# A change to a kernel

A Trainium2 kernel in raw Bass. Each change is traced through the code before it is run; then its result is given, and at the end why.

## The inputs

From the reference program:

~~~python
kernel_name = 'mk_vit_tower_d1_tok_img256_r4_06f017'
~~~

The reference program's inputs, by name, type and shape:

~~~text
x: float32 [32, 3, 64, 64]
L0_tok_W: float32 [64, 768]
L0_tok_b: float32 [64]
L0_attn_ln_g: float32 [64]
L0_attn_ln_b: float32 [64]
L0_attn_w_qkv: float32 [64, 768]
L0_attn_w_out: float32 [256, 64]
L0_attn_b_out: float32 [64]
L0_attn_res_kernel: float32 [8, 1, 33, 1]
L0_ffn_Wg: float32 [64, 8]
L0_ffn_bg: float32 [8]
L0_ffn_W1: float32 [8, 64, 128]
L0_ffn_b1: float32 [8, 128]
L0_ffn_W2: float32 [8, 128, 64]
L0_ffn_b2: float32 [8, 64]
~~~

## The kernel

This version passes the check below. Parts that the changes do not touch are left out, as marked.

~~~python
from contextlib import ExitStack
import numpy as np
import concourse.bass as bass
from concourse import mybir
F32 = mybir.dt.float32
BF16 = mybir.dt.bfloat16
F16 = mybir.dt.float16
ALU = mybir.AluOpType
ACT = mybir.ActivationFunctionType
AX = mybir.AxisListType.X
IMAGES = 32
TOKENS = 16
PADS = 112
ROWS = TOKENS + 1
PER_TILE = 7
TILES = -(-IMAGES // PER_TILE)
D = 64
HEADS = 8
DH = 32
CHUNKS = 6
EXPERTS = 8
# ... lines 22 to 24 left out
BLOCKS = [min(PER_TILE, IMAGES - PER_TILE * t) for t in range(TILES)]
R = [ROWS * n for n in BLOCKS]
OFF = [ROWS * PER_TILE * t for t in range(TILES)]
RMAX = R[0]
ALL_ROWS = ROWS * IMAGES
C = HEADS * ROWS
WIDE = 128
S = 256.0
FAR = float(2.0 ** 100)
SHIFT = 7.0 / 4.0
UNITS = [11.0 / 8.0, -27.0 / 16.0, 51.0 / -64.0 + SHIFT * 27.0 / 8.0, -51.0 / 64.0, -51.0 / 64.0 - 4.0 * SHIFT]
# ... lines 36 to 38 left out
CST = dict(ident=128, blocks=RMAX, wcol=ROWS, wsym=ROWS, eye=ROWS, selw=PER_TILE,
           before=EXPERTS * EXPERTS, farl=RMAX, farr=RMAX)
def starts(widths):
    out, at = {}, 0
# ... lines 43 to 46 left out
def vit_layer(nc, x_in, p128_in, p65_in, p119_in, b2_in, cst_in, out):
    with ExitStack() as ctx:
        def sb(name, shape, dt=F32):
            return ctx.enter_context(nc.sbuf_tensor(name, shape, dt))
        def sem(name):
            return ctx.enter_context(nc.semaphore(name))
        x_sb = sb("x_sb", [128, CHUNKS * ALL_ROWS])
        col128, n128 = starts(P128)
        col65, n65 = starts(P65)
        col119, n119 = starts(P119)
        colc, nc_ = starts(CST)
        p128 = sb("p128", [128, n128])
        p65 = sb("p65", [128, n65])
        p119 = sb("p119", [RMAX, n119])
# ... lines 61 to 64 left out
        def v65(name, rows=D):
            return p65[0:rows, col65[name][0]:col65[name][1]]
        def v119(name):
            return p119[:, col119[name][0]:col119[name][1]]
        def const(name, rows=128):
            return cst[0:rows, colc[name][0]:colc[name][1]]
        tokw = v128("tokw").rearrange("p (c e) -> p c e", c=CHUNKS)
        wvT = v128("wvT").rearrange("p (c e) -> p c e", c=2)
        woutbd = v128("woutbd").rearrange("p (c n) -> p c n", c=2)
        w2 = v128("w2").rearrange("p (e d) -> p e d", e=EXPERTS)
        wqk = v65("wqk", 128).rearrange("p (c m) -> p c m", c=4)
        toep = v119("toep").rearrange("p (h c) -> p h c", h=HEADS)
        ident = const("ident")
# ... lines 78 to 82 left out
        moments = sb("moments", [RMAX, TILES, 2])
        powarg = sb("powarg", [RMAX, TILES, 2])
        rstd = sb("rstd", [RMAX, TILES, 2])
# ... lines 86 to 96 stand in the diff
        e = sb("e", [RMAX, 2, HEADS, ROWS])
        z = sb("z", [RMAX, 2, HEADS])
        rz = sb("rz", [RMAX, 2, HEADS])
# ... lines 100 to 106 left out
        bd = sb("bd", [RMAX, TILES, 2, HEADS, WIDE], F16)
        qbd = sb("qbd", [RMAX, TILES, 2, HEADS, WIDE], F16)
        aT16 = sb("aT16", [RMAX, TILES, 2, HEADS, ROWS], F16)
        a16 = sb("a16", [RMAX, TILES, 2, HEADS, ROWS], F16)
        x16 = sb("x16", [RMAX, TILES, 2, HEADS, ROWS], F16)
        q16 = sb("q16", [RMAX, TILES, 2, HEADS, ROWS], F16)
        times = sb("times", [128, 3, 128], F16)
        units = sb("units", [RMAX, len(UNITS), HEADS + 2, ROWS], F16)
        blocks16 = sb("blocks16", [RMAX, RMAX], F16)
        unit16 = sb("unit16", [RMAX, ROWS], F16)
        xm = sb("xm", [RMAX, TILES, HEADS, ROWS])
# ... lines 118 to 124 stand in the diff
        wlast = sb("wlast", [2 * D, PAIR])
        zT = sb("zT", [128, TILES, RMAX])
        gate = sb("gate", [RMAX, EXPERTS])
# ... lines 128 to 135 left out
        ffnT = sb("ffnT", [2 * D, 2, RMAX])
        attT = sb("attT", [2 * D, 2, RMAX])
        twice = sb("twice", [2 * D, D])
# ... lines 139 to 150 stand in the diff
        def B_ATT(t): return 2 + t % 2
        def B_FFN(t): return 3 if t == TILES - 1 else 0
        AT_TURNED = 128
# ... lines 154 to 165 stand in the diff
        q_made, x_made = sem("q_made"), sem("x_made")
        mix_done, att_done, zt_done, gate_done = (sem(n) for n in ("mix_done", "att_done", "zt_done", "gate_done"))
        mix_half = sem("mix_half")
        up_done, pickT_done, pickb_done, ffn_done = (sem(n) for n in (
            "up_done", "pickT_done", "pickb_done", "ffn_done"))
        ffnT_done, ffnT_ready, attT_done, attT_ready = (sem(n) for n in (
            "ffnT_done", "ffnT_ready", "attT_done", "attT_ready"))
        dve_step = sem("dve_step")
        setup_done, choose_step, units_ready = sem("setup_done"), sem("choose_step"), sem("units_ready")
        times_ready, twice_ready, onehot_ready = sem("times_ready"), sem("twice_ready"), sem("onehot_ready")
        emb_read, arg_ready, xc_ready = sem("emb_read"), sem("arg_ready"), sem("xc_ready")
        k_ready, score_ready, score_read = sem("k_ready"), sem("score_ready"), sem("score_read")
        a_ready, abd_ready = sem("a_ready"), sem("abd_ready")
        peak_ready, peak1_ready = sem("peak_ready"), sem("peak1_ready")
        ah_ready = sem("ah_ready")
        abd_act_ready = sem("abd_act_ready")
        al_ready = sem("al_ready")
        xh_ready, xl_ready, xbd_ready, xbd_act_ready = (sem(n) for n in (
            "xh_ready", "xl_ready", "xbd_ready", "xbd_act_ready"))
        qh_ready, ql_ready, qbd_ready, qbd_act_ready = (sem(n) for n in (
            "qh_ready", "ql_ready", "qbd_ready", "qbd_act_ready"))
        scale_ready = sem("scale_ready")
        mix_ready, mixbd_ready, mixbd_act_ready = sem("mix_ready"), sem("mixbd_ready"), sem("mixbd_act_ready")
        h2_read, arg2_ready, zn_ready = sem("h2_read"), sem("arg2_ready"), sem("zn_ready")
        gate_read, pick_ready, pickT_ready, hidm_ready, res_ready = (sem(n) for n in (
            "gate_read", "pick_ready", "pickT_ready", "hidm_ready", "res_ready"))
        wvo_ready, xnT_ready, qk_ready, v_ready, e_ready = (sem(n) for n in (
            "wvo_ready", "xnT_ready", "qk_ready", "v_ready", "e_ready"))
        cols_ready, gram_read, at_ready = sem("cols_ready"), sem("gram_read"), sem("at_ready")
        zT_ready, hid_ready = sem("zT_ready"), sem("hid_ready")
        pool_setup, rstd_ready, rstd2_ready, base_ready, base_step = (sem(n) for n in (
            "pool_setup", "rstd_ready", "rstd2_ready", "base_ready", "base_step"))
        def x_tile(t, c):
            at = CHUNKS * OFF[t] + c * R[t]
# ... lines 200 to 202 left out
        def mask(t, heads=HEADS):
            m = const("blocks", R[t])[:, 0:R[t]].rearrange("p (g c) -> p g c", c=ROWS)
            return m[:, None, :, :].broadcast_to([R[t], heads, BLOCKS[t], ROWS])
        def spread(engine_tt, dst, src, t, n):
            r = slice(0, R[t])
            shape = [R[t], 2 * HEADS, n, ROWS]
            m = blocks16[r, 0:n * ROWS].rearrange("p (g c) -> p g c", c=ROWS)
            return engine_tt(
                dst[r, t, :, :, 0:n * ROWS].rearrange("p s h (g c) -> p (s h) g c", c=ROWS),
                src[r, t].rearrange("p s h c -> p (s h) c")[:, :, None, :].broadcast_to(shape),
                m[:, None, :, :].broadcast_to(shape), ALU.mult)
# ... lines 214 to 223 stand in the diff
                 ("zn", zn[:, :, :, D - 1:D], 1.0), ("wz", wz[D:, 0:EXPERTS], 0.0), ("wlast", wlast[:], 0.0),
                 ("qbd", qbd[:, 0:TILES - 1, :, :, RMAX:], 0.0), ("qbd", qbd[:, TILES - 1, :, :, R[-1]:], 0.0)]
        def filled(name):
            return max(n + 1 for n, fill in enumerate(fills) if fill[0] == name)
        @block.sync
        def _(sp):
            sp.dma_start(p128[:, 0:CHUNKS * D], p128_in[:, 0:CHUNKS * D]).then_inc(tokw_loaded, 16)
# ... lines 231 to 237 stand in the diff
            for rows, cols, at in ((0, first, 0), (D, second, EXPERTS)):
                sp.dma_start(wz[rows:rows + D - 1, at:], p65_in[0:D - 1, cols]).then_inc(wz_loaded, 16)
                sp.dma_start(wz[rows + D - 1:rows + D, at:], p65_in[D:D + 1, cols]).then_inc(wz_loaded, 16)
            sp.wait_ge(pool_setup, filled("wlast"))
            for rows, cols, at in ((0, first, 0), (D, second, EXPERTS)):
                sp.dma_start(wlast[rows:rows + D - 1, at:], p65_in[D - 1:D, cols].broadcast_to(
                    [D - 1, cols.stop - cols.start])).then_inc(wz_loaded, 16)
            sp.wait_ge(pool_setup, filled("b2"))
            sp.dma_start(b2[0:EXPERTS, :], b2_in).then_inc(bias_loaded, 16)
            for t in range(TILES):
                sp.wait_ge(res_ready, t + 1)
                sp.dma_start(out[OFF[t]:OFF[t] + R[t], :], res[0:R[t], t, :]).then_inc(stored, 16)
            sp.wait_ge(stored, 16 * TILES)
        @block.gpsimd
        def _(pool):
            def fill(n):
                if n:
                    pool.wait_ge(pool_setup, n)
                nc.gpsimd.memset(fills[n][1], fills[n][2]).then_inc(pool_setup, 1)
# ... lines 257 to 264 left out
            def base_of(t):
                r = slice(0, R[t])
                if t == 0:
                    pool.wait_ge(p119_loaded, 16)
# ... lines 269 to 276 left out
            pool.wait_ge(pool_setup, group_ends[0])
            rstd_of(0)
            for s in range(TILES + 1):
                if s + 1 < len(group_ends):
# ... lines 281 to 283 left out
                    pool.wait_ge(pool_setup, group_ends[s + 1])
# ... lines 285 to 288 left out
            pool.wait_ge(pool_setup, filled("wz"))
            pool.wait_ge(wz_loaded, 6 * 16)
            nc.gpsimd.tensor_tensor(wz[:, :], wz[:, :], wlast[:, :], ALU.subtract).then_inc(wz_ready, 1)
            for t in range(TILES):
                r = slice(0, R[t])
                pool.wait_ge(arg2_ready, t + 1)
                nc.gpsimd.tensor_tensor(rstd[r, t, 0:1], powarg[r, t, 0:1], exponent[r, 0:1],
                                        ALU.pow).then_inc(rstd2_ready, 1)
        @block.scalar
# ... lines 298 to 346 stand in the diff
                        scale=const("blocks", R[t])[:, ROWS * g:ROWS * g + 1])
                return last
            def spread_a(t):
# ... lines 350 to 367 stand in the diff
            for n, factor in enumerate(UNITS):
                nc.scalar.activation(units[:, n, 1:HEADS + 1], const("eye", RMAX)[:, None, :].broadcast_to([RMAX, HEADS, ROWS]),
                                     ACT.Copy, scale=factor * S / 7.5).then_inc(units_ready, 1)
            for n, factor in enumerate((S, -3.5 * S, -3.375 * S)):
                nc.scalar.activation(times[:, n, :], ident, ACT.Copy, scale=factor).then_inc(times_ready, 1)
            for half in range(2):
                rows = slice(D * half, D * half + D)
                nc.scalar.copy(twice[rows, :], ident[rows, rows]).then_inc(twice_ready, 1)
# ... lines 376 to 387 stand in the diff
                    softmax_exp(s - 1)
                if s >= 2:
                    columns_out(s - 2)
# ... lines 391 to 402 stand in the diff
            def first_x(t, count):
                r = slice(0, R[t])
                act.wait_ge(x_made, count)
                nc.scalar.activation(x16[r, t, 0], ps[r, B_ITER(t), AT_SQUARE:AT_SQUARE + C].rearrange("p (h c) -> p h c", c=ROWS),
# ... lines 407 to 413 stand in the diff
                nc.scalar.activation(q16[r, t, 0], ps[r, B_ITER(t), AT_SQUARE:AT_SQUARE + C].rearrange("p (h c) -> p h c", c=ROWS),
# ... lines 415 to 421 stand in the diff
                start_x(t)
                if t >= 1:
                    spread_x(t - 1, t)
# ... lines 425 to 437 left out
            def spread_mix(t):
                r = slice(0, R[t])
                act.wait_ge(mix_ready, t + 1)
                for g in range(BLOCKS[t] - MIX_ACT_BLOCKS[t], BLOCKS[t]):
                    last = nc.scalar.activation(mixbd[r, t, :, ROWS * g:ROWS * g + ROWS], mix[r, t], ACT.Copy,
                                                scale=const("blocks", R[t])[:, ROWS * g:ROWS * g + 1])
                last.then_inc(mixbd_act_ready, 1)
# ... lines 445 to 459 left out
            def gelu(t, half):
                act.wait_ge(up_done, 2 * t + half + 1)
# ... lines 462 to 466 left out
            def pick_out(t):
# ... lines 468 to 471 left out
                src = bank(B_MISC, EXPERTS, R[t])
                nc.scalar.copy(pickTb[0:EXPERTS, p, 0:R[t]], src).then_inc(pickT_ready, 1)
                nc.scalar.copy(pickT[0:EXPERTS, p, 0:R[t]], src).then_inc(pickT_ready, 1)
            def ffnT_out(t):
# ... lines 476 to 479 left out
                nc.scalar.copy(ffnT[:, p, 0:R[t]], bank(B_FFN(t), 2 * D, R[t])).then_inc(ffnT_ready, 1)
            def attT_out(t):
# ... lines 482 to 485 left out
                nc.scalar.copy(attT[:, p, 0:R[t]], bank(B_ATT(t), 2 * D, R[t])).then_inc(attT_ready, 1)
            def z_out(t):
                act.wait_ge(zt_done, t + 1)
                nc.scalar.copy(zT[:, t, 0:R[t]], bank(B_MISC, 2 * D, R[t])).then_inc(zT_ready, 1)
# ... lines 490 to 518 left out
        def _(dve):
            steps = [0]
            def own(instruction):
                steps[0] += 1
                instruction.then_inc(dve_step, 1)
                dve.wait_ge(dve_step, steps[0])
            tt, ts, stt = nc.vector.tensor_tensor, nc.vector.tensor_scalar, nc.vector.scalar_tensor_tensor
            def layernorm_stats(t, src):
                r = slice(0, R[t])
                own(nc.vector.bn_stats(stats[r, t, :], src))
                own(nc.vector.bn_aggr(moments[r, t, :], stats[r, t, :]))
# ... lines 530 to 536 stand in the diff
            def embed(t):
                r = slice(0, R[t])
                if t == 0:
                    dve.wait_ge(tokb_loaded, 16)
                dve.wait_ge(emb_done, t + 1)
                tt(h[r, t, :], bank(B_EMB, R[t], D), v119("tokb")[r, :], ALU.add).then_inc(emb_read, 1)
                dve.wait_ge(emb_read, t + 1)
                layernorm_stats(t, h[r, t, :])
                ts(powarg[r, t, 0:1], moments[r, t, 1:2], EPS, None, ALU.add).then_inc(arg_ready, 1)
                ts(powarg[r, t, 1:2], moments[r, t, 1:2], 1.0 + EPS, EPS * EPS, ALU.mult, ALU.add
                   ).then_inc(arg_ready, 1)
# ... lines 548 to 567 stand in the diff
            def softmax(t):
                r = slice(0, R[t])
                p = t % 2
                wcol = const("wcol", R[t])[:, None, :].broadcast_to([R[t], HEADS, ROWS])
                wsym = const("wsym", R[t])[:, None, :].broadcast_to([R[t], HEADS, ROWS])
                dve.wait_ge(e_ready, t + 1)
                own(tt(e[r, p], e[r, p], wcol, ALU.mult))
                own(nc.vector.tensor_reduce(z[r, p, :], e[r, p], AX, ALU.add))
                own(nc.vector.reciprocal(rz[r, p, :], z[r, p, :]))
                own(tt(e[r, p], e[r, p], rz[r, p, :, None].broadcast_to([R[t], HEADS, ROWS]), ALU.mult))
                tt(a[r, t], e[r, p], wsym, ALU.mult).then_inc(a_ready, 1)
                dve.wait_ge(a_ready, t + 1)
                nc.vector.tensor_copy(a16[r, t, 0], a[r, t]).then_inc(ah_ready, 1)
            def spread_a(t):
                r = slice(0, R[t])
                if t == 0:
                    dve.wait_ge(setup_done, 4)
# ... lines 585 to 591 stand in the diff
                pads = colw[0:rows, t0:t0 + n, :, 0:1].rearrange("p t h c -> p (t h) c")
                own(ts(pads, pads, PADS ** -0.5, None, ALU.mult))
                own(nc.vector.tensor_reduce(peaks[0:rows, t0:t0 + n],
                                            colw[0:rows, t0:t0 + n].rearrange("p t h c -> p t (h c)"),
                                            AX, ALU.max))
# ... lines 597 to 599 left out
            for s in range(TILES + 2):
# ... lines 601 to 608 left out
                if 1 <= s <= TILES:
                    if s == 1:
                        dve.wait_ge(pool_setup, filled("peaks"))
# ... lines 612 to 616 left out
            nc.vector.tensor_reduce(peak[:, :], peaks[:, :], AX, ALU.max).then_inc(peak_ready, 1)
            dve.wait_ge(peakT_done, 1)
            nc.vector.tensor_reduce(peak1[:, :], bank(B_PEAK, 1, PER_TILE), AX, ALU.max).then_inc(peak1_ready, 1)
            dve.wait_ge(peakb_done, 1)
            nc.vector.reciprocal(rscale[:, :], bank(B_PEAK, RMAX, 1)).then_inc(scale_ready, 1)
# ... lines 622 to 626 left out
            def second_x(t, count):
                r = slice(0, R[t])
                dve.wait_ge(xh_ready, count)
                stt(x16[r, t, 1], ps[r, B_ITER(t), AT_SQUARE:AT_SQUARE + C].rearrange("p (h c) -> p h c", c=ROWS), -0.25 / S,
                    x16[r, t, 0], ALU.mult, ALU.subtract).then_inc(xl_ready, 1)
            def spread_x(t, count):
                dve.wait_ge(xl_ready, count)
                spread(tt, bd, x16, t, BLOCKS[t] - ACT_BLOCKS[t]).then_inc(xbd_ready, 1)
            def second_q(t, count):
                r = slice(0, R[t])
                dve.wait_ge(qh_ready, count)
                stt(q16[r, t, 1], ps[r, B_ITER(t), AT_SQUARE:AT_SQUARE + C].rearrange("p (h c) -> p h c", c=ROWS), 1.0 / S,
                    q16[r, t, 0], ALU.mult, ALU.subtract).then_inc(ql_ready, 1)
            def spread_q(t, count):
                dve.wait_ge(ql_ready, count)
                spread(tt, qbd, q16, t, BLOCKS[t] - ACT_BLOCKS[t]).then_inc(qbd_ready, 1)
            dve.wait_ge(scale_ready, 1)
            dve.wait_ge(gram_read, TILES)
# ... lines 645 to 659 left out
                        spread_q(TILES - 1, it * TILES + TILES)
                    else:
                        spread_x(t - 1, it * TILES + (TILES + t))
# ... lines 663 to 669 stand in the diff
                dve.wait_ge(mix_half, t + 1)
                stt(mix[r, t], halves[:, 1], 1.0 / S, mix[r, t], ALU.mult, ALU.add).then_inc(mix_ready, 1)
            def spread_mix(t):
                r, n = slice(0, R[t]), BLOCKS[t] - MIX_ACT_BLOCKS[t]
                shape = [R[t], HEADS, n, ROWS]
                dve.wait_ge(mix_ready, t + 1)
                m = const("blocks", R[t])[:, 0:n * ROWS].rearrange("p (g c) -> p g c", c=ROWS)
                tt(mixbd[r, t, :, 0:n * ROWS].rearrange("p h (g c) -> p h g c", c=ROWS),
                   mix[r, t][:, :, None, :].broadcast_to(shape), m[:, None, :, :].broadcast_to(shape), ALU.mult
# ... lines 679 to 698 left out
            def attention_out(t):
# ... lines 700 to 703 left out
                tt(h2[r, t, :], base[r, t, :], ps[r, B_ATT(t), AT_TURNED:AT_TURNED + D], ALU.add).then_inc(h2_read, 1)
                dve.wait_ge(h2_read, t + 1)
                layernorm_stats(t, h2[r, t, :])
                ts(powarg[r, t, 0:1], moments[r, t, 1:2], EPS, None, ALU.add).then_inc(arg2_ready, 1)
            def normalise_h2(t):
                r = slice(0, R[t])
                if t == 0:
                    dve.wait_ge(pool_setup, filled("zn"))
# ... lines 712 to 739 left out
            def result(t):
                r = slice(0, R[t])
                dve.wait_ge(ffn_done, t + 1)
                tt(res[r, t, :], h2[r, t, :], ps[r, B_FFN(t), AT_TURNED:AT_TURNED + D], ALU.add).then_inc(res_ready, 1)
# ... lines 744 to 780 left out
        def _(pe):
            mm = nc.tensor.matmul
            def parts_product(out, stationary, moving):
                steps = [(stationary[:, i], moving[:, j]) for i in range(stationary.shape[1])
                         for j in range(moving.shape[1])]
                for i, (lhsT, rhs) in enumerate(steps):
                    last = mm(out, lhsT, rhs, start=(i == 0), stop=(i == len(steps) - 1))
                return last
# ... lines 789 to 796 stand in the diff
                if t == 0:
                    pe.wait_ge(tokw_loaded, 16)
# ... lines 799 to 802 left out
                for c in range(CHUNKS):
                    last = mm(bank(B_EMB, R[t], D), x_tile(t, c), tokw[:, c, :],
                              start=(c == 0), stop=(c == CHUNKS - 1))
                last.then_inc(emb_done, 1)
            def turn(t):
# ... lines 808 to 854 stand in the diff
                if t >= 1:
                    pe.wait_ge(cols_ready, t)
                pe.wait_ge(emb_read, min(t + 4, TILES))
                mm(ps[0:BLOCKS[t], B_COLS, AT_COLS:AT_COLS + C], const("selw", R[t])[:, 0:BLOCKS[t]],
                   a[r, t].rearrange("p h c -> p (h c)"), start=True, stop=True).then_inc(cols_done, 1)
                if t == 0:
# ... lines 861 to 886 stand in the diff
                for _ in range(n):
                    mm(bank(b, 128, 3 * 128), times[:, 0, :], times[:, :, :].rearrange("p n c -> p (n c)"),
                       start=True, stop=True)
            def keep_clock_up(n):
                for _ in range(n):
                    mm(bank(B_IDLE, 128, 512), xnT[:, 0:128], xnT[:, 0:512], start=True, stop=True)
            pe.wait_ge(pool_setup, filled("xnT"))
# ... lines 894 to 896 left out
            for s in range(TILES + 2):
# ... lines 898 to 901 left out
                elif s + 1 < TILES:
# ... lines 903 to 906 left out
                    scores(s - 1)
                if s == 1:
# ... lines 909 to 928 stand in the diff
            def times_unit(t, n, parts):
                r = slice(0, R[t])
                for i in range(2):
                    mm(ps[:, B_ITER(t), AT_SQUARE:AT_SQUARE + C], times[r, n, :],
                       parts[r, t, i].rearrange("p h c -> p (h c)"), start=False, stop=False)
            def add_unit(t, n):
                r = slice(0, R[t])
                mm(ps[:, B_ITER(t), 0:C + 2 * ROWS], times[r, 0, :], units[r, n].rearrange("p h c -> p (h c)"),
# ... lines 937 to 939 left out
            def add_square(t, spread_parts, parts):
                r = slice(0, R[t])
                for k in range(HEADS):
                    real = AT_SQUARE + k * ROWS
                    for i in range(2):
                        for j in range(2):
                            out = beside(t, real, AT_SQUARE + C) if j == 0 else beside(t, 0, real)
                            last = mm(out, spread_parts[r, t, i, k, :], parts[r, t, :, k, :],
                                      start=False, stop=(k == HEADS - 1 and i + j == 2))
                return last
            def first_square(t, count, first):
# ... lines 951 to 957 left out
                pe.wait_ge(xbd_act_ready, count)
                add_square(t, bd, x16).then_inc(q_made, 1)
            def second_square(t, count, unit):
# ... lines 961 to 964 left out
                pe.wait_ge(qbd_act_ready, count)
                add_square(t, qbd, q16).then_inc(x_made, 1)
# ... lines 967 to 978 left out
            def mix_of(t):
                r = slice(0, R[t])
                pe.wait_ge(xbd_ready, TILES * ITERS + t + 1)
                pe.wait_ge(xbd_act_ready, TILES * ITERS + t + 1)
# ... lines 983 to 987 left out
                for k in range(HEADS):
                    for i in range(2):
                        last = mm(halves[:, :, k, :], bd[r, t, i, k, :], aT16[r, t, :, k, :],
                                  start=(i == 0), stop=(i == 1))
                last.then_inc(mix_done, 1)
            for t in range(TILES - 1):
                second_square(t, TILES * (ITERS - 1) + t + 1, 4)
            mix_of(0)
            second_square(TILES - 1, TILES * ITERS, 4)
# ... lines 997 to 1002 stand in the diff
                pe.wait_ge(mixbd_act_ready, t + 1)
                if t >= 2:
# ... lines 1005 to 1012 stand in the diff
                if t == 0:
                    pe.wait_ge(twice_ready, 2)
                pe.wait_ge(attT_ready, t + 1)
                mm(ps[0:R[t], B_ATT(t), AT_TURNED:AT_TURNED + D], attT[:, t % 2, 0:R[t]], twice[:, :], start=True, stop=True
                   ).then_inc(att_done, 1)
            def turn_z(t):
# ... lines 1019 to 1021 left out
                nc.tensor.transpose(bank(B_MISC, 2 * D, R[t]), zn[0:R[t], t].rearrange("p s d -> p (s d)"),
                                    ident[0:R[t], 0:R[t]]).then_inc(zt_done, 1)
# ... lines 1024 to 1031 left out
            def up(t):
                if t >= 1:
                    pe.wait_ge(hid_ready, 2 * t)
                for k in range(EXPERTS // 2):
                    hidden = slice(EXPERTS + k * HIDDEN, EXPERTS + (k + 1) * HIDDEN)
                    low = mm(ps[:, B_UP, k * R[t]:(k + 1) * R[t]], wz[0:D, hidden], zT[0:D, t, 0:R[t]],
                             start=True, stop=True)
                    high = mm(ps[:, B_UP + 1, k * R[t]:(k + 1) * R[t]], wz[D:, hidden], zT[D:, t, 0:R[t]],
                              start=True, stop=True)
                low.then_inc(up_done, 1)
                high.then_inc(up_done, 1)
# ... lines 1043 to 1046 left out
            def picks(t):
# ... lines 1048 to 1051 left out
                for half in range(2):
                    if t >= 1:
                        pe.wait_ge(hidm_ready, 2 * (t - 1) + half + 1)
                    for k in range(4):
                        last = mm(ps[:, B_PICK + half, k * R[t]:(k + 1) * R[t]], onehot[:, 4 * half + k, :],
                                  pickTb[:, t % 2, 0:R[t]], start=True, stop=True)
                    last.then_inc(pickb_done, 1)
            def down(t):
# ... lines 1060 to 1065 left out
                low, high = ps[0:D, B_FFN(t), 0:R[t]], ps[D:2 * D, B_FFN(t), 0:R[t]]
                mm(low, b2[:, :], pickT[:, t % 2, 0:R[t]], start=True, stop=False)
                for k in range(0, EXPERTS, 2):
# ... lines 1069 to 1071 left out
                    last = mm(high, w2[:, k + 1, :], hidm[:, t % 2, k + 1, 0:R[t]], start=(k == 0), stop=(k == 6))
# ... lines 1073 to 1111 left out
def shape_constants():
# ... lines 1113 to 1124 left out
    farl, farr = np.zeros((128, RMAX)), np.zeros((128, RMAX))
# ... lines 1126 to 1132 left out
    cols, n = starts(CST)
# ... lines 1134 to 1137 left out
def pack(rows, widths, parts):
    cols, n = starts(widths)
# ... lines 1140 to 1143 left out
def kernel(x, L0_tok_W, L0_tok_b, L0_attn_ln_g, L0_attn_ln_b, L0_attn_w_qkv, L0_attn_w_out, L0_attn_b_out,
# ... lines 1145 to 1151 left out
    rows = np.zeros((CHUNKS, 128, IMAGES, ROWS), np.float32)
    rows[..., 1:] = patches
    rows = rows.reshape(CHUNKS, 128, ALL_ROWS).transpose(1, 0, 2)
# ... lines 1155 to 1158 left out
    toep = np.zeros((PER_TILE, ROWS, HEADS, ROWS), np.float32)
# ... lines 1160 to 1162 left out
    p128 = pack(128, P128, dict(
        tokw=W.T.reshape(CHUNKS, 128, D).transpose(1, 0, 2).reshape(128, -1),
        wvT=w_qkv[:, 2 * HEADS * DH:].T.reshape(2, 128, D).transpose(1, 0, 2).reshape(128, -1),
        woutbd=wout_bd.reshape(2, 128, 4 * D).transpose(1, 0, 2).reshape(128, -1),
        w2=W2.transpose(1, 0, 2).reshape(HIDDEN, -1)))
    p65 = pack(D + 1, P65, dict(
        wqk=w_qkv[:, :2 * HEADS * DH],
        ln=np.stack([g, b], axis=1),
        wg=np.concatenate([Wg, bg[None, :]], axis=0),
        w1=np.concatenate([W1.transpose(1, 0, 2).reshape(D, -1), b1.reshape(1, -1)], axis=0)))
    p119 = pack(RMAX, P119, dict(
        tokb=np.broadcast_to(tok_b, (RMAX, D)), bout=np.broadcast_to(b_out, (RMAX, D)),
        toep=toep.reshape(RMAX, -1)))
# ... lines 1176 to 1184 left out
~~~

## The check

Each version is built for the chip and then run in the instruction-level simulator with its race detector on. The run must end, and the outputs must be finite and agree with the reference within bounds. A version can fail by a data race, a semaphore race, a deadlock, NaN or inf, wrong values, a read of memory that it has not written, or a refusal by the build. The simulator fills memory that was never written with NaN and refuses most reads of bytes that still belong to an earlier tile.

## Change 1, to the kernel above

~~~diff
--- before.py
+++ after.py
@@ -86,11 +86,11 @@
         exponent = sb("exponent", [RMAX, 2])
         zero = sb("zero", [RMAX, HEADS])
         warm = sb("warm", [RMAX, 2])
-        xc = sb("xc", [RMAX, TILES, D])
+        xc = sb("xc", [RMAX, TILES, 2, D])
         xnT = sb("xnT", [128, ALL_ROWS])
         qT = sb("qT", [128, 2, 2, RMAX])
-        kT = sb("kT", [128, 2, 2, 4, RMAX])
-        wvo = sb("wvo", [128, HEADS * D])
+        kT = sb("kT", [128, 2, 2, RMAX])
+        wvo = sb("wvo", [128, HEADS // 2 * D])
         v = sb("v", [RMAX, TILES, HEADS * D])
         score = sb("score", [RMAX, 2, HEADS, ROWS])
         smax = sb("smax", [RMAX, 2, HEADS])
@@ -118,7 +118,7 @@
         mix = sb("mix", [RMAX, TILES, HEADS, ROWS])
         mixbd = sb("mixbd", [RMAX, TILES, HEADS, RMAX])
         farl = sb("farl", [128, RMAX], BF16)
-        farr = sb("farr", [128, 4, RMAX], BF16)
+        farr = sb("farr", [128, 2, RMAX], BF16)
         zn = sb("zn", [RMAX, TILES, 2, D])
         PAIR = EXPERTS + EXPERTS // 2 * HIDDEN
         wz = sb("wz", [2 * D, PAIR])
@@ -139,12 +139,11 @@
         ps = ctx.enter_context(nc.psum_tensor("ps", [128, 8, 512], F32))
         def bank(b, rows, cols):
             return ps[0:rows, b, 0:cols]
-        B_EMB, B_K, B_V = 0, 1, 2
+        B_EMB, B_KQV, AT_Q, AT_V = 0, 1, 128, 256
         B_COLS, AT_COLS = 0, D
         B_SCORE = 3
-        B_XT, B_GRAM, B_Q, AT_Q = 5, 5, 5, 256
-        B_AT = 6
-        B_WVO, B_PEAK, B_IDLE = 6, 0, 7
+        B_TURN, AT_TURN = 7, C
+        B_WVO, B_PEAK, B_IDLE = 7, 0, 7
         def B_ITER(t): return 2 + t
         AT_SQUARE = ROWS
         def B_MIX(t): return (0, 1, 7, 6, 0)[t]
@@ -154,12 +153,13 @@
         B_MISC, B_UP, B_PICK = 1, 4, 6
         x_in_sem = [sem(f"x_loaded{t}") for t in range(TILES)]
         tokw_loaded, wv_loaded, p65_loaded = sem("tokw_loaded"), sem("wv_loaded"), sem("p65_loaded")
+        toep_loaded = sem("toep_loaded")
         p119_loaded, cst_loaded, ffn_loaded = sem("p119_loaded"), sem("cst_loaded"), sem("ffn_loaded")
         bias_loaded, tokb_loaded = sem("bias_loaded"), sem("tokb_loaded")
         wz_loaded, wz_ready = sem("wz_loaded"), sem("wz_ready")
         stored = sem("stored")
-        wvo_done, emb_done, xt_done, k_done, q_done, v_done = (sem(n) for n in (
-            "wvo_done", "emb_done", "xt_done", "k_done", "q_done", "v_done"))
+        wvo_done, emb_done, xt_done, q_done, v_done = (sem(n) for n in (
+            "wvo_done", "emb_done", "xt_done", "q_done", "v_done"))
         score_done, cols_done, gram_done, at_done = (sem(n) for n in (
             "score_done", "cols_done", "gram_done", "at_done"))
         peakT_done, peakb_done = sem("peakT_done"), sem("peakb_done")
@@ -214,10 +214,11 @@
         def by_image(ap):
             return ap.rearrange("p h (g c) -> p h g c", c=ROWS)
         ACT_BLOCKS = [2] * (TILES - 1) + [1]
+        A_ACT_BLOCKS = [3] * (TILES - 1) + [1]
         MIX_ACT_BLOCKS = [3] * (TILES - 1) + [1]
         block = ctx.enter_context(nc.Block())
-        fills = [("exponent", exponent[:], -0.5), ("xnT", xnT[:], 0.0), ("p65", p65[D:, 0:col65["wg"][0]], 0.0),
-                 ("wvo", wvo[D:, :], 0.0), ("units", units[:, :, 0, :], 0.0), ("units", units[:, :, HEADS + 1, :], 0.0), ("kT", kT[:], 0.0),
+        fills = [("exponent", exponent[:], -0.5), ("xnT", xnT[:], 0.0),
+                 ("units", units[:, :, 0, :], 0.0), ("units", units[:, :, HEADS + 1, :], 0.0),
                  ("peaks", peaks[:], 0.0), ("ones1", ones1[:], 1.0 / S), ("zero", zero[:], 0.0),
                  ("bd", bd[:, 0:TILES - 1, :, :, RMAX:], 0.0), ("bd", bd[:, TILES - 1, :, :, R[-1]:], 0.0),
                  ("b2", b2[:], 0.0), ("pickT", pickT[:], 0.0), ("pickTb", pickTb[:], 0.0),
@@ -231,7 +232,11 @@
             for t in range(TILES):
                 cols = slice(CHUNKS * OFF[t], CHUNKS * (OFF[t] + R[t]))
                 sp.dma_start(x_sb[:, cols], x_in[:, cols]).then_inc(x_in_sem[t], 16)
-            sp.dma_start(p119[:, D:], p119_in[:, D:]).then_inc(p119_loaded, 16)
+            toep_at = col119["toep"][0]
+            sp.dma_start(p119[:, D:toep_at], p119_in[:, D:toep_at]).then_inc(p119_loaded, 16)
+            for c in range(2):
+                sp.dma_start(toep[:, c::2, :], p119_in[:, toep_at + 4 * ROWS * c:toep_at + 4 * ROWS * (c + 1)].rearrange(
+                    "p (j n) -> p j n", n=ROWS)).then_inc(toep_loaded, 16)
             sp.dma_start(p128[:, col128["w2"][0]:], p128_in[:, col128["w2"][0]:]).then_inc(ffn_loaded, 16)
             first = slice(col65["wg"][0], col65["w1"][0] + EXPERTS // 2 * HIDDEN)
             second = slice(col65["w1"][0] + EXPERTS // 2 * HIDDEN, n65)
@@ -298,49 +303,45 @@
         def _(act):
             act.dma_start(p119[:, 0:D], p119_in[:, 0:D]).then_inc(tokb_loaded, 16)
             act.dma_start(cst[:, :], cst_in).then_inc(cst_loaded, 16)
-            early = slice(0, col65["w1"][0])
-            act.dma_start(p65[0:D, early], p65_in[0:D, early]).then_inc(p65_loaded, 16)
+            early = slice(0, col65["wg"][0])
+            for half in range(2):
+                act.dma_start(p65[D * half:D * half + D, early], p65_in[0:D, early]).then_inc(p65_loaded, 16)
             wv = slice(col128["wvT"][0], col128["w2"][0])
             act.dma_start(p128[:, wv], p128_in[:, wv]).then_inc(wv_loaded, 16)
-            ln = v65("ln")
+            ln = v65("ln", 128)
             act.wait_ge(pool_setup, filled("exponent"))
             nc.scalar.activation(warm[:, :], exponent[:, :], ACT.Exp)
             def turned(t):
                 if t == 0:
-                    act.wait_ge(p65_loaded, 16)
+                    act.wait_ge(p65_loaded, 32)
                     act.wait_ge(pool_setup, filled("xnT"))
                 act.wait_ge(xt_done, t + 1)
                 cols = slice(OFF[t], OFF[t] + R[t])
                 nc.scalar.activation(
-                    xnT[0:D, cols].rearrange("p (n s) -> p n s", s=ROWS)[:, :, 1:ROWS],
-                    bank(B_XT, D, R[t]).rearrange("p (n s) -> p n s", s=ROWS)[:, :, 1:ROWS],
+                    xnT[:, cols].rearrange("p (n s) -> p n s", s=ROWS)[:, :, 1:ROWS],
+                    bank(B_TURN, 2 * D, R[t]).rearrange("p (n s) -> p n s", s=ROWS)[:, :, 1:ROWS],
                     ACT.Identity, bias=ln[:, 1:2], scale=ln[:, 0:1]).then_inc(xnT_ready, 1)
             def q_k_out(t):
                 p = t % 2
-                if t == 0:
-                    act.wait_ge(pool_setup, filled("kT"))
-                act.wait_ge(k_done, t + 1)
+                act.wait_ge(q_done, t + 1)
+                if t >= 1:
+                    act.wait_ge(v_done, t + 1)
                 if t >= 2:
-                    act.wait_ge(score_done, 2 * (t - 1))
-                for j in range(4):
-                    rows = slice(DH * j, DH * j + DH)
-                    nc.scalar.copy(kT[rows, p, :, j, 0:R[t]],
-                                   bank(B_K, 128, 2 * R[t])[rows].rearrange("p (c n) -> p c n", c=2)
-                                   ).then_inc(qk_ready, 1)
-                act.wait_ge(q_done, t + 1)
-                nc.scalar.activation(qT[:, p, :, 0:R[t]],
-                                     ps[:, B_Q, AT_Q:AT_Q + 2 * R[t]].rearrange("p (c n) -> p c n", c=2),
+                    act.wait_ge(score_done, t - 1)
+                nc.scalar.copy(kT[:, p, :, 0:R[t]], ps[:, B_KQV:B_KQV + 2, 0:R[t]]).then_inc(qk_ready, 1)
+                nc.scalar.activation(qT[:, p, :, 0:R[t]], ps[:, B_KQV:B_KQV + 2, AT_Q:AT_Q + R[t]],
                                      ACT.Copy, scale=DH ** -0.5).then_inc(qk_ready, 1)
             def v_out(t):
                 r = slice(0, R[t])
                 act.wait_ge(v_done, t + 1)
-                nc.scalar.copy(v[r, t, :], bank(B_V, R[t], HEADS * D)).then_inc(v_ready, 1)
+                nc.scalar.copy(v[r, t, :].rearrange("p (g n) -> p g n", g=2), ps[r, B_KQV:B_KQV + 2, AT_V:AT_V + 4 * D]
+                               ).then_inc(v_ready, 1)
             def softmax_exp(t):
                 act.wait_ge(score_ready, t + 1)
                 nc.scalar.activation(e[0:R[t], t % 2], score[0:R[t], t % 2], ACT.Exp).then_inc(e_ready, 1)
-            def spread_last(dst, src, t):
-                r = slice(0, R[t])
-                for g in range(BLOCKS[t] - ACT_BLOCKS[t], BLOCKS[t]):
+            def spread_last(dst, src, t, n):
+                r = slice(0, R[t])
+                for g in range(BLOCKS[t] - n, BLOCKS[t]):
                     last = nc.scalar.activation(
                         dst[r, t, :, :, ROWS * g:ROWS * g + ROWS].rearrange("p s h c -> p (s h) c"),
                         src[r, t].rearrange("p s h c -> p (s h) c"), ACT.Copy,
@@ -350,18 +351,18 @@
                 if t == 0:
                     act.wait_ge(cst_loaded, 16)
                 act.wait_ge(al_ready, t + 1)
-                spread_last(bd, a16, t).then_inc(abd_act_ready, 1)
+                spread_last(bd, a16, t, A_ACT_BLOCKS[t]).then_inc(abd_act_ready, 1)
             def columns_out(t):
                 act.wait_ge(cols_done, t + 1)
                 nc.scalar.copy(colw[0:BLOCKS[t], t], ps[0:BLOCKS[t], B_COLS, AT_COLS:AT_COLS + C].rearrange(
                     "p (h c) -> p h c", c=ROWS)).then_inc(cols_ready, 1)
             def gram_out(t):
                 act.wait_ge(gram_done, t + 1)
-                nc.scalar.copy(xm[0:R[t], t], bank(B_GRAM, R[t], C).rearrange(
+                nc.scalar.copy(xm[0:R[t], t], bank(B_TURN, R[t], C).rearrange(
                     "p (h c) -> p h c", c=ROWS)).then_inc(gram_read, 1)
             def turned_a(t):
                 act.wait_ge(at_done, t + 1)
-                nc.scalar.copy(aT16[0:R[t], t].rearrange("p s h c -> p (s h c)"), bank(B_AT + t % 2, R[t], 2 * C)
+                nc.scalar.copy(aT16[0:R[t], t].rearrange("p s h c -> p (s h c)"), ps[0:R[t], B_TURN, AT_TURN:AT_TURN + 2 * C]
                                ).then_inc(at_ready, 1)
             act.wait_ge(cst_loaded, 16)
             act.wait_ge(pool_setup, filled("units"))
@@ -376,12 +377,13 @@
             nc.scalar.copy(onehot[:, :, :], ident[:, 0:EXPERTS][:, :, None].broadcast_to([128, EXPERTS, HIDDEN])
                            ).then_inc(onehot_ready, 1)
             def wvo_out():
-                act.wait_ge(pool_setup, filled("wvo"))
                 act.wait_ge(wvo_done, 1)
-                nc.scalar.copy(wvo[0:D, :], bank(B_WVO, D, HEADS * D)).then_inc(wvo_ready, 1)
+                nc.scalar.copy(wvo[:, :], bank(B_WVO, 128, 4 * D)).then_inc(wvo_ready, 1)
             for s in range(TILES + 2):
                 if s < TILES:
                     turned(s)
+                if s == 1:
+                    v_out(0)
                 if s >= 2:
                     spread_a(s - 2)
                 if 1 <= s <= TILES:
@@ -391,12 +393,12 @@
                     gram_out(s - 2)
                 if s < TILES:
                     q_k_out(s)
+                if s == 0:
+                    wvo_out()
+                elif s < TILES:
+                    v_out(s)
                 if s >= 2:
                     turned_a(s - 2)
-                if s == 0:
-                    wvo_out()
-                if s < TILES:
-                    v_out(s)
             def start_x(t):
                 r = slice(0, R[t])
                 nc.scalar.activation(x16[r, t, 0], xm[r, t], ACT.Copy, scale=rscale[r, 0:1]).then_inc(xh_ready, 1)
@@ -407,7 +409,7 @@
                                      ACT.Copy, scale=-0.25 / S).then_inc(xh_ready, 1)
             def spread_x(t, count):
                 act.wait_ge(xl_ready, count)
-                spread_last(bd, x16, t).then_inc(xbd_act_ready, 1)
+                spread_last(bd, x16, t, ACT_BLOCKS[t]).then_inc(xbd_act_ready, 1)
             def first_q(t, count):
                 r = slice(0, R[t])
                 act.wait_ge(q_made, count)
@@ -415,7 +417,7 @@
                                      ACT.Copy, scale=1.0 / S).then_inc(qh_ready, 1)
             def spread_q(t, count):
                 act.wait_ge(ql_ready, count)
-                spread_last(qbd, q16, t).then_inc(qbd_act_ready, 1)
+                spread_last(qbd, q16, t, ACT_BLOCKS[t]).then_inc(qbd_act_ready, 1)
             nc.scalar.activation(warm[:, :], exponent[:, :], ACT.Gelu)
             act.wait_ge(scale_ready, 1)
             for t in range(TILES):
@@ -530,7 +532,7 @@
             def masks():
                 dve.wait_ge(cst_loaded, 16)
                 nc.vector.tensor_copy(farl[:, :], const("farl")).then_inc(setup_done, 1)
-                nc.vector.tensor_copy(farr[:, :, :], const("farr")[:, None, :].broadcast_to([128, 4, RMAX])
+                nc.vector.tensor_copy(farr[:, :, :], const("farr")[:, None, :].broadcast_to([128, 2, RMAX])
                                       ).then_inc(setup_done, 1)
                 nc.vector.tensor_copy(blocks16[:, :], const("blocks", RMAX)).then_inc(setup_done, 1)
                 ts(unit16[:, :], const("eye", RMAX), 0.0, None, ALU.is_gt).then_inc(setup_done, 1)
@@ -548,20 +550,19 @@
             def normalise(t):
                 r = slice(0, R[t])
                 dve.wait_ge(rstd_ready, t + 1)
-                ts(xc[r, t, :], h[r, t, :], moments[r, t, 0:1], rstd[r, t, 1:2], ALU.subtract, ALU.mult
+                ts(xc[r, t], h[r, t, None, :].broadcast_to([R[t], 2, D]), moments[r, t, 0:1], rstd[r, t, 1:2], ALU.subtract, ALU.mult
                    ).then_inc(xc_ready, 1)
             def scores_out(t):
                 r = slice(0, R[t])
                 p = t % 2
                 if t >= 2:
                     dve.wait_ge(e_ready, t - 1)
-                for c in range(2):
-                    dve.wait_ge(score_done, 2 * t + c + 1)
-                    nc.vector.tensor_reduce(
-                        score[r, p, 4 * c:4 * c + 4, :],
-                        bank(B_SCORE + c, R[t], 4 * R[t]).rearrange("p (h g c) -> p h c g", h=4, c=ROWS),
-                        AX, ALU.max).then_inc(score_read, 1)
-                dve.wait_ge(score_read, 2 * (t + 1))
+                dve.wait_ge(score_done, t + 1)
+                own(nc.vector.tensor_reduce(
+                    score[r, p],
+                    ps[r, B_SCORE:B_SCORE + 4, :].rearrange("p b (c n) -> p (b c) n", c=2)[:, :, 0:R[t]].rearrange(
+                        "p h (g c) -> p h c g", c=ROWS),
+                    AX, ALU.max))
                 own(nc.vector.tensor_reduce(smax[r, p, :], score[r, p], AX, ALU.max))
                 tt(score[r, p], score[r, p], smax[r, p, :, None].broadcast_to([R[t], HEADS, ROWS]),
                    ALU.subtract).then_inc(score_ready, 1)
@@ -585,7 +586,7 @@
                 dve.wait_ge(ah_ready, t + 1)
                 tt(a16[r, t, 1], a[r, t], a16[r, t, 0], ALU.subtract).then_inc(al_ready, 1)
                 dve.wait_ge(al_ready, t + 1)
-                spread(tt, bd, a16, t, BLOCKS[t] - ACT_BLOCKS[t]).then_inc(abd_ready, 1)
+                spread(tt, bd, a16, t, BLOCKS[t] - A_ACT_BLOCKS[t]).then_inc(abd_ready, 1)
             def column_peaks(tiles, rows):
                 n = len(tiles)
                 t0 = tiles[0]
@@ -663,7 +664,7 @@
             def mix_out(t):
                 r = slice(0, R[t])
                 if t == 0:
-                    dve.wait_ge(p119_loaded, 16)
+                    dve.wait_ge(toep_loaded, 32)
                 dve.wait_ge(mix_done, t + 1)
                 halves = bank(B_MIX(t), R[t], 2 * C).rearrange("p (s h c) -> p s h c", s=2, c=ROWS)
                 stt(mix[r, t], halves[:, 0], 1.0 / S, toep[r], ALU.mult, ALU.add).then_inc(mix_half, 1)
@@ -789,8 +790,7 @@
             def w_v_w_out():
                 pe.wait_ge(wv_loaded, 16)
                 for c in range(2):
-                    last = mm(ps[0:D, B_WVO, c * 4 * D:(c + 1) * 4 * D], wvT[:, c, :], woutbd[:, c, :],
-                              start=True, stop=True)
+                    last = mm(ps[D * c:D * c + D, B_WVO, 0:4 * D], wvT[:, c, :], woutbd[:, c, :], start=True, stop=True)
                 last.then_inc(wvo_done, 1)
             def embed(t):
                 pe.wait_ge(x_in_sem[t], 16)
@@ -808,47 +808,52 @@
                 pe.wait_ge(xc_ready, t + 1)
                 if t == 0:
                     pe.wait_ge(cst_loaded, 16)
+                if t == 1:
+                    pe.wait_ge(wvo_ready, 1)
+                if t >= 3:
+                    pe.wait_ge(gram_read, t - 2)
+                    pe.wait_ge(at_ready, t - 2)
+                nc.tensor.transpose(bank(B_TURN, 2 * D, R[t]), xc[0:R[t], t].rearrange("p s d -> p (s d)"), ident[0:R[t], 0:R[t]]
+                                    ).then_inc(xt_done, 1)
+            def half(g):
+                return slice(D * g, D * g + D)
+            def project_k_q(t):
+                cols = slice(OFF[t], OFF[t] + R[t])
+                pe.wait_ge(xnT_ready, t + 1)
+                if t == 0:
+                    pe.wait_ge(p65_loaded, 32)
                 if t >= 1:
-                    pe.wait_ge(qk_ready, 5 * t)
-                nc.tensor.transpose(bank(B_XT, D, R[t]), xc[0:R[t], t, :], ident[0:R[t], 0:R[t]]
-                                    ).then_inc(xt_done, 1)
-            def project_k_q(t):
-                cols = xnT[:, OFF[t]:OFF[t] + R[t]]
-                pe.wait_ge(xnT_ready, t + 1)
-                if t == 0:
-                    pe.wait_ge(p65_loaded, 16)
-                if t >= 1:
-                    pe.wait_ge(qk_ready, 5 * t)
-                for c in range(2):
-                    last = mm(ps[:, B_K, c * R[t]:(c + 1) * R[t]], wqk[:, 2 + c, :], cols, start=True, stop=True)
-                last.then_inc(k_done, 1)
-                if t >= 2:
-                    pe.wait_ge(gram_read, t - 1)
-                for c in range(2):
-                    at = AT_Q + c * R[t]
-                    last = mm(ps[:, B_Q, at:at + R[t]], wqk[:, c, :], cols, start=True, stop=True)
+                    pe.wait_ge(v_ready, t)
+                for which, at in ((1, 0), (0, AT_Q)):
+                    for c in range(2):
+                        last = mm(ps[:, B_KQV + c, at:at + R[t]], wqk[half(c), 2 * which + c, :], xnT[half(c), cols],
+                                  start=True, stop=True)
                 last.then_inc(q_done, 1)
             def project_v(t):
-                cols = xnT[:, OFF[t]:OFF[t] + R[t]]
-                if t == 0:
-                    pe.wait_ge(pool_setup, filled("wvo"))
+                cols = slice(OFF[t], OFF[t] + R[t])
+                if t == 0:
                     pe.wait_ge(wvo_ready, 1)
-                if t >= 1:
-                    pe.wait_ge(v_ready, t)
-                mm(bank(B_V, R[t], HEADS * D), cols, wvo[:, :], start=True, stop=True).then_inc(v_done, 1)
+                    pe.wait_ge(qk_ready, 2)
+                for g in range(2):
+                    last = mm(ps[0:R[t], B_KQV + g, AT_V:AT_V + 4 * D], xnT[half(g), cols], wvo[half(g), :], start=True, stop=True)
+                last.then_inc(v_done, 1)
             def scores(t):
                 p = t % 2
-                pe.wait_ge(qk_ready, 5 * (t + 1))
+                pe.wait_ge(qk_ready, 2 * (t + 1))
                 if t == 0:
                     pe.wait_ge(setup_done, 2)
+                if t >= 1:
+                    pe.wait_ge(score_ready, t)
+                for j in range(4):
+                    rows = slice(DH * j, DH * j + DH)
+                    out = ps[0:R[t], B_SCORE + j, :].rearrange("p (c n) -> p c n", c=2)[:, :, 0:R[t]]
+                    mm(out, farl[rows, 0:R[t]], farr[rows, :, 0:R[t]], start=True, stop=False)
                 for c in range(2):
-                    if t >= 1:
-                        pe.wait_ge(score_read, 2 * (t - 1) + c + 1)
-                    out = bank(B_SCORE + c, R[t], 4 * R[t])
-                    mm(out.rearrange("p (h n) -> p h n", h=4), farl[:, 0:R[t]], farr[:, :, 0:R[t]],
-                       start=True, stop=False)
-                    mm(out.rearrange("p (h n) -> p h n", h=4), qT[:, p, c, 0:R[t]], kT[:, p, c, :, 0:R[t]],
-                       start=False, stop=True).then_inc(score_done, 1)
+                    for j in range(4):
+                        rows = slice(DH * j, DH * j + DH)
+                        last = mm(ps[0:R[t], B_SCORE + j, 256 * c:256 * c + R[t]], qT[rows, p, c, 0:R[t]], kT[rows, p, c, 0:R[t]],
+                                  start=False, stop=(c == 1))
+                last.then_inc(score_done, 1)
             def gram(t):
                 r = slice(0, R[t])
                 pe.wait_ge(a_ready, t + 1)
@@ -861,26 +866,25 @@
                     pe.wait_ge(pool_setup, filled("bd"))
                 if t >= 1:
                     pe.wait_ge(gram_read, t)
+                    pe.wait_ge(at_ready, t)
                 pe.wait_ge(xnT_ready, min(t + 3, TILES))
-                pe.wait_ge(qk_ready, 5 * min(t + 2, TILES))
                 if t == TILES - 1:
-                    stream(5, B_K)
+                    stream(5, B_KQV)
                 pe.wait_ge(abd_ready, t + 1)
                 pe.wait_ge(abd_act_ready, t + 1)
                 for k in range(HEADS):
-                    last = parts_product(ps[:, B_GRAM, k * ROWS:(k + 1) * ROWS], bd[r, t, :, k],
+                    last = parts_product(ps[:, B_TURN, k * ROWS:(k + 1) * ROWS], bd[r, t, :, k],
                                          a16[r, t, :, k])
                 last.then_inc(gram_done, 1)
             def turn_a(t):
                 r = slice(0, R[t])
                 if t == 0:
                     pe.wait_ge(setup_done, 4)
-                if t >= 2:
-                    pe.wait_ge(at_ready, t - 1)
+                pe.wait_ge(gram_read, t + 1)
                 for part in range(2):
                     for k in range(HEADS):
-                        at = (part * HEADS + k) * ROWS
-                        last = mm(ps[:, B_AT + t % 2, at:at + ROWS], bd[r, t, part, k, :], unit16[r, :],
+                        at = AT_TURN + (part * HEADS + k) * ROWS
+                        last = mm(ps[:, B_TURN, at:at + ROWS], bd[r, t, part, k, :], unit16[r, :],
                                   start=True, stop=True)
                 last.then_inc(at_done, 1)
             def stream(n, b):
@@ -909,20 +913,22 @@
                     project_v(0)
                 if s == TILES + 1:
                     pe.wait_ge(times_ready, 3)
-                    stream(9, B_K)
+                    pe.wait_ge(v_ready, TILES)
+                    stream(9, B_KQV)
                 if s >= 2:
                     gram(s - 2)
-                    turn_a(s - 2)
                 if 1 <= s < TILES:
                     project_k_q(s)
                     project_v(s)
+                if s >= 2:
+                    turn_a(s - 2)
             pe.wait_ge(peak_ready, 1)
             nc.tensor.transpose(bank(B_PEAK, 1, PER_TILE), peak[:, :], ident[0:PER_TILE, 0:PER_TILE]
                                 ).then_inc(peakT_done, 1)
-            stream(3, B_K)
+            stream(3, B_KQV)
             pe.wait_ge(peak1_ready, 1)
             mm(bank(B_PEAK, RMAX, 1), ones1[:, :], peak1[:, :], start=True, stop=True).then_inc(peakb_done, 1)
-            stream(7, B_K)
+            stream(7, B_KQV)
             pe.wait_ge(v_ready, TILES)
             pe.wait_ge(at_ready, TILES)
             pe.wait_ge(pool_setup, filled("qbd"))
@@ -997,6 +1003,9 @@
             mix_of(1)
             mix_of(2)
             stream(3, B_ATT(0))
+            def v_of(t, k):
+                head = HEADS // 2 * (k % 2) + k // 2
+                return v[0:R[t], t, head * D:(head + 1) * D]
             def attention(t):
                 r = slice(0, R[t])
                 pe.wait_ge(mixbd_ready, t + 1)
@@ -1005,8 +1014,8 @@
                     pe.wait_ge(h2_read, t - 1)
                 low, high = ps[0:D, B_ATT(t), 0:R[t]], ps[D:2 * D, B_ATT(t), 0:R[t]]
                 for k in range(0, HEADS, 2):
-                    mm(low, v[r, t, k * D:(k + 1) * D], mixbd[r, t, k, 0:R[t]], start=(k == 0), stop=(k == HEADS - 2))
-                    last = mm(high, v[r, t, (k + 1) * D:(k + 2) * D], mixbd[r, t, k + 1, 0:R[t]],
+                    mm(low, v_of(t, k), mixbd[r, t, k, 0:R[t]], start=(k == 0), stop=(k == HEADS - 2))
+                    last = mm(high, v_of(t, k + 1), mixbd[r, t, k + 1, 0:R[t]],
                               start=(k == 0), stop=(k == HEADS - 2))
                 last.then_inc(attT_done, 1)
             def turn_attention(t):
~~~

### Trace

1. Diff in order.
- `xc` gains an axis of 2; `kT` and `wvo` shrink; `farr` goes from 4 copies to 2.
- K, Q and V share banks 1 and 2 (columns 0, 128, 256). Scores use banks 3 to 6. Turn, gram, turned a, wvo and idle use bank 7.
- New `toep_loaded`; `k_done` goes. `A_ACT_BLOCKS` is 3,3,3,3,1. Fills of p65, wvo and kT go.
- SP splits the p119 load and permutes toep. ACT loads p65 into both halves.
- ACT drains are recounted and reordered; `spread_last` takes `n`.
- DVE: doubled `xc`, one score reduction, fewer a blocks, wait on `toep_loaded`.
- PE: row-tiled projections and scores, new bank 7 waits, `turn_a` moved, streams on `B_KQV`, `v_of`.

2. Head order. Is it permuted consistently? Scores put chunk c, group j in bank 3+j at 256*c. The reduction's `"p b (c n) -> p (b c) n"` gives position k=2j+c, which is head 4c+j. `v_of` gives 4*(k%2)+k//2: k=0 is 0, k=1 is 4, k=7 is 7. `toep[:, c::2, :]` puts source heads 4c..4c+3 at 2j+c. `mixbd[r, t, k]` is by position. `v` is stored as g*256+j*64, i.e. true head times D. All agree. The merged (b c) stride is uniform, 512 = 2*256.

3. Halves. `xc[r, t]` holds the row twice, so the transpose yields 128 partitions with lanes 64 to 127 repeating 0 to 63. `ln` and `wqk` are read on 128 rows; the two DMAs fill both halves for columns before `wg`, and both readers wait for 32. The order of P65 is in lines left out; the old p65 fill ended at the same column and covered wqk's lower half. The `xnT` fill still gives zero pad columns. `wvo` rows 64c..64c+63 come from chunk c, matching `xnT[half(g)]` times `wvo[half(g)]`, which gives heads 4g to 4g+3.

4. PSUM row tiles. The Trainium skill's PSUM page forbids two row tiles in one bank at once. K and Q: half c writes only bank 1+c. V: half g writes bank 1+g. Scores: group j writes only bank 3+j, the far product included. For wvo the two products are column tiles of bank 7 in different quadrants, which that page allows.

5. Score accumulation. The far product has `start=True` over columns 0..118 and 256..374 of bank 3+j, setting those bits; then c=0 and c=1 add with `start=False`. No other start touches that bank meanwhile. K, Q and V starts clear bits only, and none of these products accumulates. Widths fit: 119 under 128, 128+119 under 256, 256+256=512.

6. Banks 1 and 2 in time. t=0: K,Q, then ACT copies (qk_ready 2), then `project_v(0)` waits 2, then `v_out(0)`. t=1: K,Q wait v_ready 1, V follows directly, and ACT waits q_done 2 and v_done 2 before reading. t=4 likewise, with v_ready 4. So ACT never reads beside a PE write. `stream(9, B_KQV)` has v_ready 5 ahead of it, and the stream inside gram(4) comes after that in queue order.

7. Does ACT's order hang? ACT s=1: turned(1), v_out(0), exp(0), q_k_out(1), v_out(1). PE s=1: scores(0), project_v(0), project_k_q(1), project_v(1). `v_out(0)` needs project_v(0), which needs qk_ready 2 and wvo_ready from ACT s=0. exp(0) needs score_ready 1, from scores(0). No cycle. s=2: gram(0), K/Q(2), V(2), turn_a(0) against gram_out(0), q_k_out(2), v_out(2), turned_a(0): matching order.

8. Where does `turn(t)` sit? The loop lines are left out. The old `turn` waited `qk_ready, 5 * t`, which needs project_k_q(t-1); so it cannot precede that call on PE, and for t=3 it is issued after step 2's project_k_q(2). With turn(s) at step s, turn(3) waits gram_read 1 and at_ready 1, both made in step 2. turn(4) waits 2 and 2, made in step 3.

9. Bank 7. gram(s-2) waits `xnT_ready` t+3, covering turn(s)'s read, and gram_read t with at_ready t. turn_a waits gram_read t+1; its columns are 136..407. turn(2) follows project_k_q(1), which waited xnT_ready 2. turn(1) waits wvo_ready 1. Could w_v_w_out and turn(0) overwrite each other? The call is in lines left out. After project_k_q(0), which waits xnT_ready 1, it is safe; ACT's `wvo_out()` after `q_k_out(0)` fits that place, but the print does not settle it. `keep_clock_up` reads xnT, so a call behind turn(0) and ahead of the wait for xnT_ready 1 would race with ACT even before the change; ahead of turn(0) it is safe.

10. Removed fills. Printed users of `filled("wvo")` and `filled("kT")` are removed with them. A use in the unprinted group code would fail at `max`; none is visible. kT is read only over 0:R[t], which the copy writes. Reuse of kT and qT at t=2 waits score_done 1, which is scores(0).

11. bd hand-over. Block 4 of tiles 0 to 3 is now ACT's in the a phase and DVE's in the x phase. DVE's spread_x follows xl_ready, which follows xh_ready from ACT's `start_x`, queued after every spread_a and turned_a. turned_a waited at_done, so turn_a's reads of bd are over. gram waits both halves. For tile 4 the split stays 3 and 1.

12. Score reuse. scores(t) waits score_ready t, set after `own` of the reduction, so banks 3 to 6 have been read. The x phase writes banks 2 to 6 after v_ready 5 and at_ready 5, and at_ready 5 lies behind every score read.

13. Far mask. Group j now contracts only `farl[rows]` and `farr[rows]`, 32 rows. Does every 32-row group hold the full mask? Both arrays are 128 rows and were contracted whole before; the filling lines are left out. If the mask stands in one group only, three banks would go unmasked and values would be wrong. If it is repeated per group, each sum is right, and the old sum was merely four times as far. This stays open.

14. toep. Two DMAs give 32 and `mix_out` waits 32, the full total. `p119_loaded` still covers the middle columns for Pool.

15. Weighing: no printed line leads to a fault. Open points are the far rows (wrong values), the place of w_v_w_out (wrong values or a race), and unseen uses of removed names. The riskiest new access is the shared bank 7, closed by `pe.wait_ge(gram_read, t - 2)` with `pe.wait_ge(at_ready, t - 2)` and `pe.wait_ge(gram_read, t + 1)`. The forecast is a pass, with wrong values as the chief alternative.

Verdict before the run: it passes the check (chance of passing: 74 in 100).

### Result

The version passed the check. It also gave the right result on a Trainium2 chip.

## Why change 1 passed

A near version failed with a data race:

~~~text
PsumBankConflict: PSUM bank conflict (core 0): Activation READ(ps) and the earlier PE WRITE(ps) both use PSUM bank 1, partitions 0-31, and nothing orders them: the earlier instruction is PE instruction #47 and engine Activation is only synchronized with PE instructions through #46.
Prior Instruction I-1115 :  PE Matmult out=[dt.float32@ps_set+768:[[4096, 119], [1, 256]]] in=[dt.float32@wvo_set:[[256, 64], [1, 256]], dt.float32@xnT_set+119:[[544, 64], [1, 119]]] start_tensor_calc=True stop_tensor_calc=True tile_size=(64, 128) tile_position=(0, 0) 
[cut]
~~~

From that version to this one:

~~~diff
--- before.py
+++ after.py
@@ -325,4 +325,6 @@
                 p = t % 2
                 act.wait_ge(q_done, t + 1)
+                if t >= 1:
+                    act.wait_ge(v_done, t + 1)
                 if t >= 2:
                     act.wait_ge(score_done, t - 1)
~~~

The place that the near version shows breaking is the shared K, Q and V banks. In banks 1 and 2, `q_k_out` drains columns 0 and 128 onward, while `project_v` writes from column 256.

For t=0, PE holds V back with `pe.wait_ge(qk_ready, 2)`. For t≥1 that wait is absent and V follows K and Q on PE, so ACT must wait instead: `act.wait_ge(v_done, t + 1)`. `pe.wait_ge(v_ready, t)` then keeps the next tile's K and Q behind ACT's drains.

The near version lacked ACT's v_done wait. Its message names PE instruction #47 writing `ps_set+768`, which is 512+256: bank 1 at `AT_V`. `xnT_set+119` makes it tile 1's V product from half 0. ACT was synchronized only through #46, likely the last Q matmul that raises `q_done`. The ACT instruction is cut off; it is likely the K copy in `q_k_out(1)`.

The rule is in the message and the Trainium skill's PSUM page: two engines may not use one bank and quadrant unordered, even at disjoint columns. The page reports a hardware error for this; no chip run of the near version is shown. The passing version also gave the right result on a chip.

The trace in hindsight. The forecast was right. Step 6 decided it: "ACT waits q_done 2 and v_done 2 before reading" includes the `v_done` wait that the near version lacked. Step 15 put bank 7 first as the riskiest access, but the near version's run shows only bank 1.

Steps 8, 9, 10 and 13 rested on left-out lines: the place of `turn` in the loop, the `w_v_w_out` call, unseen uses of removed names, and the far rows. The pass settles that the build accepts the names, that the far mask suffices in each 32-row group for the tested inputs, and that the simulator reported no race in bank 7 with the calls as placed. Where those calls stand remains unprinted.

To carry over. When a change packs products with different drains into one PSUM bank, check for each tile that the reader waits for every matmul PE may already have issued into that bank, or that PE waits for the drain; disjoint columns do not order them.
